# Moving the x preparation one token further ahead and reordering the Vector, Scalar and Sync steps of the pipelined expert MLP

A Trainium2 kernel in raw Bass, reviewed for correctness before it was run.

## The reference

~~~python
import numpy as np
import jax
import jax.numpy as jnp
def _softmax(x, axis=-1):
    return jax.nn.softmax(x, axis=axis)
def _gelu(x):
    return jax.nn.gelu(x, approximate=True)
def _silu(x):
    return jax.nn.silu(x)
def _sigmoid(x):
    return jax.nn.sigmoid(x)
def _layernorm(x, axis=-1, eps=1e-05):
    m = jnp.mean(x, axis=axis, keepdims=True)
    v = jnp.var(x, axis=axis, keepdims=True)
    return (x - m) / jnp.sqrt(v + eps)
def _scatter_add(tgt, idx, src, axis=0):
    return tgt.at[idx].add(src)
def _segment_sum(src, seg, n):
    return jax.ops.segment_sum(src, seg, n)
kernel_name = 'mk_cond_seq_d2_seqx_r2_309a82'
def setup_inputs(seed: int=0):
    np.random.seed(seed)
    _w = jnp.asarray
    def _rec_inputs():
        import jax
        import jax.numpy as jnp
        _rk = jax.random.key(seed)
        x = -0.0002928 + 1 * jax.random.normal(jax.random.fold_in(_rk, 1), (128, 128, 512), jnp.float32)
        _lenS = 128 - jax.random.randint(jax.random.fold_in(_rk, 7), (128,), 0, max(1, 128 // 4) + 1, jnp.int32)
        _lenS2 = 128 - jax.random.randint(jax.random.fold_in(_rk, 8), (128,), 0, max(1, 128 // 4) + 1, jnp.int32)
        itok_B_0_7 = jax.random.randint(jax.random.fold_in(_rk, 11), (128,), 0, 8, jnp.int32)
        condB_theta = jax.random.uniform(jax.random.fold_in(_rk, 12), (128,), jnp.float32, 0.0, 0.983423)
        condB_phi = jax.random.uniform(jax.random.fold_in(_rk, 13), (128,), jnp.float32, 0.0, 0.961312)
        return (x, itok_B_0_7, condB_theta, condB_phi)
    x, itok_B_0_7, condB_theta, condB_phi = _rec_inputs()
    def _L0_cond_setup():
        import jax, jax.numpy as jnp
        import numpy as np
        E, H, I = (8, 512, 2048)
        B, S = (4, 512)
        LN_EPS = 1e-12
        key = jax.random.key(seed)
        ks = jax.random.split(key, 8)
        x = jax.random.normal(ks[0], (B, S, H), dtype=jnp.float32)
        expert_idx = jax.random.randint(ks[1], (B,), 0, E, dtype=jnp.int64)
        Wi = jax.random.normal(ks[2], (E, H, I), dtype=jnp.float32) * 0.02
        bi = jnp.zeros((E, I), dtype=jnp.float32)
        Wo = jax.random.normal(ks[3], (E, I, H), dtype=jnp.float32) * 0.02
        bo = jnp.zeros((E, H), dtype=jnp.float32)
        gamma = jnp.ones((E, H), dtype=jnp.float32)
        beta = jnp.zeros((E, H), dtype=jnp.float32)
        return {'input_tensor': x, 'expert_idx': expert_idx, 'Wi': Wi, 'bi': bi, 'Wo': Wo, 'bo': bo, 'gamma': gamma, 'beta': beta}
    _L0_cond_all = _L0_cond_setup()
    _L0_cond_in = {k: v for k, v in _L0_cond_all.items() if k in ('Wi', 'bi', 'Wo', 'bo', 'gamma', 'beta')}
    del _L0_cond_all
    def _L1_cond_setup():
        import jax, jax.numpy as jnp
        import numpy as np
        key = jax.random.key(seed)
        k1, k2, k3 = jax.random.split(key, 3)
        B, N, D = (16, 2048, 512)
        embeddings = jax.random.normal(k1, (B, N, D), dtype=jnp.float32)
        theta = jax.random.uniform(k2, (B,), dtype=jnp.float32)
        phi = jax.random.uniform(k3, (B,), dtype=jnp.float32)
        return {'embeddings': embeddings, 'theta': theta, 'phi': phi}
    _L1_cond_all = _L1_cond_setup()
    _L1_cond_in = {k: v for k, v in _L1_cond_all.items() if k in ()}
    del _L1_cond_all
    return {'x': x, 'itok_B_0_7': itok_B_0_7, 'condB_theta': condB_theta, 'condB_phi': condB_phi, 'L0_cond_Wi': _L0_cond_in['Wi'], 'L0_cond_bi': _L0_cond_in['bi'], 'L0_cond_Wo': _L0_cond_in['Wo'], 'L0_cond_bo': _L0_cond_in['bo'], 'L0_cond_gamma': _L0_cond_in['gamma'], 'L0_cond_beta': _L0_cond_in['beta']}
def reference(x, itok_B_0_7, condB_theta, condB_phi, L0_cond_Wi, L0_cond_bi, L0_cond_Wo, L0_cond_bo, L0_cond_gamma, L0_cond_beta):
    import jax
    import jax.numpy as jnp
    def _L0_cond_ref(input_tensor, expert_idx, Wi, bi, Wo, bo, gamma, beta):
        import jax, jax.numpy as jnp
        import numpy as np
        E, H, I = (8, 512, 2048)
        B, S = (4, 512)
        LN_EPS = 1e-12
        Wi_b = Wi[expert_idx]
        bi_b = bi[expert_idx]
        Wo_b = Wo[expert_idx]
        bo_b = bo[expert_idx]
        g_b = gamma[expert_idx]
        be_b = beta[expert_idx]
        h = jax.nn.gelu(jnp.einsum('bsh,bhi->bsi', input_tensor, Wi_b) + bi_b[:, None, :], approximate=False)
        o = jnp.einsum('bsi,bih->bsh', h, Wo_b) + bo_b[:, None, :]
        r = o + input_tensor
        mu = jnp.mean(r, axis=-1, keepdims=True)
        var = jnp.mean(jnp.square(r - mu), axis=-1, keepdims=True)
        y = (r - mu) * jax.lax.rsqrt(var + LN_EPS)
        return y * g_b[:, None, :] + be_b[:, None, :]
    def _L1_cond_ref(embeddings, theta, phi):
        import jax, jax.numpy as jnp
        import numpy as np
        B, N, D = embeddings.shape
        e = embeddings.reshape(B, N, D // 4, 4)
        ct = jnp.cos(theta)[:, None, None]
        st = jnp.sin(theta)[:, None, None]
        cp = jnp.cos(phi)[:, None, None]
        sp = jnp.sin(phi)[:, None, None]
        x0, x1, x2, x3 = (e[..., 0], e[..., 1], e[..., 2], e[..., 3])
        out = jnp.stack([x0 * ct + x1 * st, -x0 * st + x1 * ct, x2 * cp + x3 * sp, -x2 * sp + x3 * cp], axis=-1)
        return out.reshape(B, N, D)
    x = _L0_cond_ref(x, itok_B_0_7, L0_cond_Wi, L0_cond_bi, L0_cond_Wo, L0_cond_bo, L0_cond_gamma, L0_cond_beta)
    x = _L1_cond_ref(x, condB_theta, condB_phi)
    return x
_drawn_inputs = setup_inputs
def setup_inputs(seed=0):
    import zlib
    import numpy as np
    out = dict(_drawn_inputs(seed))
    spreads = {'L0_cond_bi': (0.0, 0.1),
     'L0_cond_bo': (0.0, 0.1),
     'L0_cond_gamma': (1.0, 0.2),
     'L0_cond_beta': (0.0, 0.1)}
    factors = {}
    for name, (base, spread) in spreads.items():
        noise = np.random.default_rng([zlib.crc32(name.encode()), seed]).standard_normal(out[name].shape)
        drawn = base * np.exp(spread * noise) if base else spread * noise
        out[name] = jnp.asarray(drawn.astype(out[name].dtype))
    for name, factor in factors.items():
        out[name] = (out[name] * factor).astype(out[name].dtype)
    return out
~~~

## The kernel before

This version passed the check below.

~~~python
import concourse.bass as bass
from concourse import mybir
from contextlib import ExitStack
F32 = mybir.dt.float32
F16 = mybir.dt.float16
I32 = mybir.dt.int32
ALU = mybir.AluOpType
ACT = mybir.ActivationFunctionType
AX = mybir.AxisListType
ADD_LANES = bass.bass_isa.ReduceOp.add
P = 128
BANK = 512
LN_EPS = 1e-12
EXP1 = 1 << 23
EXP2 = 1 << 24
SCALE, INVERSE, BOUND = 204, 50, 65
SCALE_F, INVERSE_F = 268, -14
TWO_PI_PARTS = (6.28125, 0.0019350051879882812, 3.0199159819567e-07)
TO_INTEGER = 1.5 * 2.0 ** 23
BELOW_PI = 3.1415925
class Steps:
    def __init__(self, engine, sem):
        self.engine, self.sem, self.n = engine, sem, 0
    def step(self, ins):
        ins.then_inc(self.sem, 1)
        self.n += 1
        self.engine.wait_ge(self.sem, self.n)
    def clear(self):
        self.engine.sem_clear(self.sem)
        self.n = 0
def expert_mlp_rotate_kernel(nc, x, itok, theta, phi, Wi, bi, Wo, bo, gamma, beta, out):
    S, T, H = x.shape
    E, _, I = Wi.shape
    KH, KI = H // P, I // P
    NB = I // BANK
    GC = KI // NB
    Q = 4
    QN = H * I // P // Q
    XB = 6
    HB = 2
    WO_SPLIT = 2
    assert T == P and S == P and H == BANK and E % 2 == 0 and NB == Q == KH
    ctx = ExitStack()
    with ctx:
        def sb(name, shape, dt=F32):
            return ctx.enter_context(nc.sbuf_tensor(name, shape, dt))
        def pb(name, shape, dt=F32):
            return ctx.enter_context(nc.psum_tensor(name, shape, dt))
        def sem(name):
            return ctx.enter_context(nc.semaphore(name))
        wi16 = sb("wi16", [P, 2, 2, KH, I], F16)
        wo16 = sb("wo16", [P, 2, 2, KI, H], F16)
        staged = sb("staged", [P, 2, QN])
        bi_all = sb("bi_all", [P, 2, I])
        bgb_all = sb("bgb_all", [P, 2, 3, H])
        hid = sb("hid", [P, I])
        h16 = sb("h16", [P, HB, 2, BANK], F16)
        hT16 = sb("hT16", [P, NB, 2, GC, P], F16)
        xbuf = sb("xbuf", [P, XB, H])
        x16 = sb("x16", [P, 2, H], F16)
        xT16 = sb("xT16", [P, 2, 2, KH, P], F16)
        y = sb("y", [P, H])
        turned = sb("turned", [P, H])
        rot = sb("rot", [P, S, 8])
        tab = sb("tab", [1, 3 * S + 2 * E + 1], I32)
        BATCH, RANK, BUF, EXPERT, BEFORE = 0, S, 2 * S, 3 * S, 3 * S + E
        tok = sb("tok", [P, 7])
        SS, SX, ZS, TM, TB = (tok[:, j:j + 1] for j in range(5))
        HSCALE = [tok[:, j:j + 1] for j in (5, 6)]
        inv = sb("inv", [P, XB, 2])
        ISX, ISH = range(2)
        ex = sb("ex", [P, 2, 4])
        IWI, AWI, NBI, IWO = range(4)
        wscale = sb("wscale", [P, 2])
        ln = sb("ln", [P, 16])
        consts = sb("consts", [P, 6], I32)
        pool_s = sb("pool_s", [P, 4])
        boot_ss = sb("boot_ss", [P, 2 * Q + 2])
        z_ps = pb("z_ps", [P, NB, BANK])
        o_ps = pb("o_ps", [P, 2, BANK])
        sq_ps = pb("sq_ps", [P, BANK])
        boot_ps = pb("boot_ps", [P, BANK])
        keys_i = hid[:, 0:129].bitcast(I32)
        iota_i = hid[:, 132:261].bitcast(I32)
        keys_e = hid[:, 264:393]
        keys_k = hid[:, 396:525]
        iota_f = hid[:, 528:657]
        less = hid[:, 660:788]
        onehot = hid[:, 792:920]
        onehot_r = hid[:, 924:924 + E]
        after_r = hid[:, 940:940 + E + 1]
        ones = hid[:, 960:961]
        cols = hid[:, 964:980]
        angle = hid[:, 980:1010]
        spread = hid[:, 1024:1024 + 4 * P]
        s_idx = sem("s_idx")
        s_angin = sem("s_angin")
        s_iota = sem("s_iota")
        s_pool = sem("s_pool")
        s_dve = sem("s_dve")
        s_act = sem("s_act")
        s_ang = sem("s_ang")
        s_sin = sem("s_sin")
        s_less = sem("s_less")
        s_rankp = sem("s_rankp")
        s_onehot = sem("s_onehot")
        s_tabp = sem("s_tabp")
        s_tables = sem("s_tables")
        s_braw = [sem(f"s_braw{i}") for i in range(2 * Q)]
        s_bsq = sem("s_bsq")
        s_bsqp = sem("s_bsqp")
        s_bsum = sem("s_bsum")
        s_bscale = sem("s_bscale")
        s_bhi = sem("s_bhi")
        s_blo = sem("s_blo")
        s_bpool = sem("s_bpool")
        s_bias = [sem(f"s_bias{i}") for i in range(2)]
        s_bgb = [sem(f"s_bgb{i}") for i in range(2)]
        s_bbias = sem("s_bbias")
        s_stage = [sem(f"s_stage{i}") for i in range(2)]
        s_wi = sem("s_wi")
        s_wo = sem("s_wo")
        s_x = [sem(f"s_x{i}") for i in range(2)]
        s_y = sem("s_y")
        s_sq = sem("s_sq")
        s_sx = sem("s_sx")
        s_xT = sem("s_xT")
        s_xhi = sem("s_xhi")
        s_xlo = sem("s_xlo")
        s_g1 = sem("s_g1")
        s_z = sem("s_z")
        s_gelu = sem("s_gelu")
        s_hT = [sem(f"s_hT{i}") for i in range(NB)]
        s_hhi = sem("s_hhi")
        s_hlo = [sem(f"s_hlo{i}") for i in range(NB)]
        s_g2 = sem("s_g2")
        s_res = sem("s_res")
        s_ln = sem("s_ln")
        s_done = sem("s_done")
        block = ctx.enter_context(nc.Block())
        def slot_value(engine, table, s, top, least=0):
            return engine.value_load(tab[0:1, bass.ds(s + table, 1)], min_val=least, max_val=top)
        def pipeline(engine, iteration):
            iteration(1, 1)
            iteration(2, 0)
            with engine.Fori(1, (S - 4) // 2) as i:
                iteration(i * 2 + 1, 1, True)
                iteration(i * 2 + 2, 0, True)
            for s in range(S - 3, S + 2):
                iteration(s, s % 2)
        def there(s, d, inner):
            return inner or 0 <= s + d < S
        def wi_quarter(e, q):
            return Wi[bass.ds(e, 1), q * P:(q + 1) * P, :].rearrange("e p n -> p (e n)")
        def wo_quarter(e, q):
            rows = slice(q * GC * P, (q + 1) * GC * P)
            return Wo[bass.ds(e, 1), rows, :].rearrange("e (c p) n -> p (e c) n", p=P)
        def by_rows(region):
            return region.rearrange("p (c n) -> p c n", n=H)
        def load_bi(queue, e, b, landed):
            queue.dma_start(bi_all[:, b, :], bi[bass.ds(e, 1), :].broadcast_to([P, I])).then_inc(landed, 16)
        def load_bgb(queue, e, b, landed):
            for j, v in enumerate((bo, gamma, beta)):
                queue.dma_start(bgb_all[:, b, j, :], v[bass.ds(e, 1), :].broadcast_to([P, H])).then_inc(landed, 16)
        @block.sync
        def _(sp):
            sp.dma_start(keys_i[:, 0:S], itok.partition_broadcast(P)).then_inc(s_idx, 16)
            sp.dma_start(keys_i[:, S:S + 1], itok.rearrange("(p o) -> p o", o=1)).then_inc(s_idx, 16)
            sp.dma_start(angle[:, 0:1], theta.rearrange("(p o) -> p o", o=1)).then_inc(s_angin, 16)
            sp.dma_start(angle[:, 1:2], phi.rearrange("(p o) -> p o", o=1)).then_inc(s_angin, 16)
            sp.wait_ge(s_tables, 1)
            e0 = slot_value(sp, EXPERT, 0, E - 1)
            raw = wi16[:, 1].rearrange("p a k n -> p (a k n)").bitcast(F32)
            for q in range(Q):
                sp.dma_start(raw[:, q * QN:(q + 1) * QN], wi_quarter(e0, q)).then_inc(s_braw[q], 16)
            load_bi(sp, e0, 0, s_bbias)
            load_bgb(sp, e0, 0, s_bbias)
            def transpose_x(k):
                sp.wait_ge(s_xlo, 1)
                sp.sem_clear(s_xlo)
                sp.dma_start_transpose(xT16[:, k].rearrange("p a k t -> p (a k) t"),
                                       x16[:].rearrange("p a n -> p (a n)")).then_inc(s_xT, 16)
            def transpose_h(n):
                sp.wait_ge(s_hlo[n], 1)
                sp.sem_clear(s_hlo[n])
                sp.dma_start_transpose(hT16[:, n].rearrange("p a c t -> p (a c) t"),
                                       h16[:, n % HB].rearrange("p a t -> p (a t)")).then_inc(s_hT[n], 16)
            def iteration(s, k, inner=False):
                if there(s, -1, inner):
                    transpose_h(NB - 1)
                if there(s, 1, inner):
                    transpose_x(1 - k)
                if there(s, 0, inner):
                    for n in range(NB - 1):
                        transpose_h(n)
            iteration(-1, 1)
            iteration(0, 0)
            pipeline(sp, iteration)
        @block.gpsimd
        def _(pool):
            g = nc.gpsimd
            chain = Steps(pool, s_pool)
            g.iota(iota_i[:, 0:S], [[1, S]], base=0, channel_multiplier=0)
            g.iota(iota_i[:, S:S + 1], [[1, 1]], base=0, channel_multiplier=1)
            for j, c in enumerate((EXP2, EXP1, SCALE * EXP1, INVERSE * EXP1, (INVERSE + 30) * EXP1,
                                   BOUND * EXP1)):
                last = g.memset(consts[:, j:j + 1], c)
            last.then_inc(s_iota, 1)
            def scale_of(ss, scale_out, outs, chain):
                c = consts
                chain.step(g.tensor_tensor(pool_s[:, 1:2].bitcast(I32), ss.bitcast(I32), c[:, 0:1], ALU.divide))
                chain.step(g.tensor_tensor(pool_s[:, 2:3].bitcast(I32), pool_s[:, 1:2].bitcast(I32), c[:, 1:2], ALU.mult))
                t = pool_s[:, 2:3].bitcast(I32)
                if scale_out is not None:
                    chain.step(g.tensor_tensor(scale_out.bitcast(I32), c[:, 2:3], t, ALU.subtract))
                for o, j in outs:
                    chain.step(g.tensor_tensor(o.bitcast(I32), t, c[:, j:j + 1], ALU.add))
            def scales(what, ss, b, chain):
                col = lambda k: ex[:, b, k:k + 1]
                if what == "wi":
                    scale_of(ss, wscale[:, 0:1], [(col(IWI), 3), (col(AWI), 4)], chain)
                elif what == "wo":
                    scale_of(ss, wscale[:, 1:2], [(col(IWO), 3)], chain)
                else:
                    scale_of(ss, None, [(col(NBI), 5)], chain)
            def boot_matrix(m):
                pool.wait_ge(s_bsum, m + 1)
                chain.step(g.partition_all_reduce(pool_s[:, 0:1], boot_ss[:, 2 * Q + m:2 * Q + m + 1], P, ADD_LANES))
                scales(("wi", "wo")[m], pool_s[:, 0:1], 0, chain)
                g.engine_nop().then_inc(s_bscale, 1)
            def boot_bias():
                pool.wait_ge(s_bbias, 64)
                for n in range(NB):
                    piece = bi_all[:, 0, n * BANK:(n + 1) * BANK]
                    chain.step(g.tensor_tensor((y if n else turned)[:], piece, piece, ALU.mult))
                    if n:
                        chain.step(g.tensor_tensor(turned[:], turned[:], y[:], ALU.add))
                w = BANK // 2
                while w:
                    chain.step(g.tensor_tensor(turned[:, 0:w], turned[:, 0:w], turned[:, w:2 * w], ALU.add))
                    w //= 2
                scales("bi", turned[:, 0:1], 0, chain)
                g.engine_nop().then_inc(s_bscale, 1)
            PIECE = 512
            def fold(acc):
                w = QN // 2
                while w:
                    chain.step(g.tensor_tensor(acc[:, 0:w], acc[:, 0:w], acc[:, w:2 * w], ALU.add))
                    w //= 2
                return acc[:, 0:1]
            def split(hi, lo, raw, scale):
                chain.step(g.tensor_scalar(hi, raw, scale, 1.0, ALU.mult, ALU.mult))
                chain.step(g.tensor_scalar(raw, raw, scale, 1.0, ALU.mult, ALU.mult))
                chain.step(g.tensor_tensor(lo, raw, hi, ALU.subtract))
            flat = lambda w, b: w[:, b].rearrange("p a k n -> p (a k n)")
            acc0 = flat(wo16, 0).bitcast(F32)[:, Q * QN // 2:Q * QN // 2 + QN]
            first_raw = flat(wi16, 1).bitcast(F32)[:, 0:QN]
            pool.wait_ge(s_braw[0], 16)
            chain.step(g.tensor_tensor(acc0, first_raw, first_raw, ALU.mult))
            chain.step(g.tensor_copy(boot_ss[:, 0:1], fold(acc0)))
            g.engine_nop().then_inc(s_bsqp, 1)
            boot_matrix(0)
            boot_bias()
            boot_matrix(1)
            for q in range(WO_SPLIT, Q):
                pool.wait_ge(s_braw[Q + q], 16)
                for at in range(q * QN, (q + 1) * QN, PIECE):
                    p = slice(at, at + PIECE)
                    split(flat(wo16, 0)[:, p], flat(wo16, 0)[:, Q * QN + at:Q * QN + at + PIECE],
                          flat(wo16, 1).bitcast(F32)[:, p], wscale[:, 1:2])
                g.engine_nop().then_inc(s_bpool, 1)
            pool.wait_ge(s_blo, Q + WO_SPLIT)
            g.engine_nop().then_inc(s_wo, 1)
            def rank(r, b):
                chain.clear()
                boot = r == 1
                e = slot_value(pool, EXPERT, r, E - 1)
                before = None if boot else slot_value(pool, BEFORE, r - 1, S, 1)
                def stage(j):
                    m, q = j // (2 * Q), j % Q
                    to = staged[:, j % 2, :]
                    if m == 0:
                        pool.dma_start(to, wi_quarter(e, q)).then_inc(s_stage[j % 2], 16)
                    else:
                        pool.dma_start(by_rows(to), wo_quarter(e, q)).then_inc(s_stage[j % 2], 16)
                def quarter(j):
                    pool.wait_ge(s_stage[j % 2], ((r - 1) * 2 * Q + j // 2 + 1) * 16)
                    return staged[:, j % 2, :]
                def used(j):
                    if j + 2 < 4 * Q:
                        stage(j + 2)
                stage(0)
                stage(1)
                j = 0
                for m, w in enumerate((wi16, wo16)):
                    hi = w[:, b, 0].rearrange("p k n -> p (k n)")
                    lo = w[:, b, 1].rearrange("p k n -> p (k n)")
                    room = lo.bitcast(F32)
                    acc, sq = room[:, 0:QN], room[:, QN:2 * QN]
                    for q in range(Q):
                        raw = quarter(j)
                        if j == 0 and not boot:
                            pool.wait_ge(s_res, before)
                        if j == 2 * Q and not boot:
                            pool.wait_ge(s_ln, before)
                        for at in range(0, QN, PIECE):
                            p = slice(at, at + PIECE)
                            to = (acc if q == 0 else sq)[:, p]
                            chain.step(g.tensor_tensor(to, raw[:, p], raw[:, p], ALU.mult))
                            if q:
                                chain.step(g.tensor_tensor(acc[:, p], acc[:, p], sq[:, p], ALU.add))
                        used(j)
                        if j == 0:
                            load_bi(pool, e, b, s_bias[b])
                        if j == 2 * Q:
                            load_bgb(pool, e, b, s_bgb[b])
                        j += 1
                    fold(acc)
                    chain.step(g.partition_all_reduce(pool_s[:, 0:1], acc[:, 0:1], P, ADD_LANES))
                    scales(("wi", "wo")[m], pool_s[:, 0:1], b, chain)
                    if m == 0:
                        pool.wait_ge(s_bias[b], (r + 1) // 2 * 16)
                        chain.step(g.tensor_tensor(acc, bi_all[:, b, :], bi_all[:, b, :], ALU.mult))
                        fold(acc)
                        scales("bi", acc[:, 0:1], b, chain)
                    for q in range(Q):
                        raw = quarter(j)
                        for at in range(0, QN, PIECE):
                            p, o = slice(at, at + PIECE), slice(q * QN + at, q * QN + at + PIECE)
                            split(hi[:, o], lo[:, o], raw[:, p], wscale[:, m:m + 1])
                        used(j)
                        j += 1
                    if m == 1:
                        pool.wait_ge(s_bgb[b], (r + 1) // 2 * 48)
                    g.engine_nop().then_inc((s_wi, s_wo)[m], 1)
            for r in range(1, E):
                rank(r, r % 2)
        @block.scalar
        def _(act):
            a = nc.scalar
            chain = Steps(act, s_act)
            def load_x(s, k, b):
                act.dma_start(xbuf[:, bass.ds(s % XB, 1), :].rearrange("p a n -> p (a n)"),
                              x[bass.ds(b, 1), :, :].rearrange("a t n -> t (a n)")).then_inc(s_x[k], 16)
            def x_of(s):
                return xbuf[:, bass.ds(s % XB, 1), :].rearrange("p a n -> p (a n)")
            def fetch_x(s, k):
                b = slot_value(act, BATCH, s, S - 1)
                if not isinstance(s, int) or s >= XB:
                    act.wait_ge(s_done, s - XB + 1)
                load_x(s, k, b)
            def sum_x(s, k):
                act.wait_ge(s_x[k], 16)
                act.sem_clear(s_x[k])
                a.activation(sq_ps[:], x_of(s), ACT.Square, accum_out=SS).then_inc(s_sq, 1)
            def hi_x(s):
                act.wait_ge(s_sx, 1)
                act.sem_clear(s_sx)
                a.activation(x16[:, 0, :], x_of(s), ACT.Copy, scale=SX).then_inc(s_xhi, 1)
            def gelu_bank(s, k, n):
                hb = hid[:, n * BANK:(n + 1) * BANK]
                act.wait_ge(s_z, s * NB + n + 1)
                a.activation(hb, hb, ACT.Gelu).then_inc(s_gelu, 1)
                act.wait_ge(s_gelu, s * NB + n + 1)
                if n >= HB:
                    act.wait_ge(s_hT[n - HB], (s + 1) * 16)
                elif not isinstance(s, int) or s >= 1:
                    act.wait_ge(s_hT[n - HB + NB], s * 16)
                a.activation(h16[:, n % HB, 0, :], hb, ACT.Copy, scale=HSCALE[k]).then_inc(s_hhi, 1)
            def store(s):
                b = slot_value(act, BATCH, s, S - 1)
                act.wait_ge(s_done, s + 1)
                act.dma_start(out[bass.ds(b, 1), :, :].rearrange("a t n -> t (a n)"), y[:]).then_inc(s_y, 16)
            def iteration(s, k, inner=False):
                ahead, here = there(s, 1, inner), there(s, 0, inner)
                if there(s, 2, inner):
                    fetch_x(s + 2, k)
                if ahead:
                    sum_x(s + 1, 1 - k)
                if here:
                    gelu_bank(s, k, 0)
                if ahead:
                    hi_x(s + 1)
                if here:
                    for n in range(1, NB):
                        gelu_bank(s, k, n)
                if there(s, -2, inner):
                    store(s - 2)
            raws = [w[:, 1].rearrange("p a k n -> p (a k n)").bitcast(F32) for w in (wi16, wo16)]
            his = [w[:, 0, 0].rearrange("p k n -> p (k n)") for w in (wi16, wo16)]
            drop = his[1].bitcast(F32)[:, 0:QN]
            def squares(m, q):
                act.wait_ge(s_braw[m * Q + q], 16)
                n = m * Q + q
                chain.step(a.activation(drop, raws[m][:, q * QN:(q + 1) * QN], ACT.Square,
                                        accum_out=boot_ss[:, n:n + 1]))
                a.nop().then_inc(s_bsq, 1)
            def hi_parts(m):
                act.wait_ge(s_bscale, (1, 3)[m])
                for q in range((Q, WO_SPLIT)[m]):
                    c = slice(q * QN, (q + 1) * QN)
                    a.activation(his[m][:, c], raws[m][:, c], ACT.Copy,
                                 scale=wscale[:, m:m + 1]).then_inc(s_bhi, 1)
            act.wait_ge(s_tables, 1)
            load_x(0, 0, slot_value(act, BATCH, 0, S - 1))
            act.wait_ge(s_tables, 2)
            e0 = slot_value(act, EXPERT, 0, E - 1)
            fetch_x(1, 1)
            sum_x(0, 0)
            squares(0, 1)
            hi_x(0)
            squares(0, 2)
            squares(0, 3)
            for q in range(Q):
                act.dma_start(by_rows(raws[1][:, q * QN:(q + 1) * QN]),
                              wo_quarter(e0, q)).then_inc(s_braw[Q + q], 16)
            act.wait_ge(s_ang, 1)
            a.activation(angle[:, 20:24], angle[:, 16:20], ACT.Sin).then_inc(s_sin, 1)
            hi_parts(0)
            for q in range(Q):
                squares(1, q)
            iteration(0, 0)
            hi_parts(1)
            pipeline(act, iteration)
            act.wait_ge(s_y, 16 * S)
        @block.vector
        def _(dve):
            v = nc.vector
            chain = Steps(dve, s_dve)
            step = chain.step
            step(v.memset(ones, 1.0))
            dve.wait_ge(s_idx, 32)
            dve.wait_ge(s_iota, 1)
            step(v.tensor_copy(keys_e, keys_i))
            step(v.tensor_copy(iota_f, iota_i))
            step(v.tensor_scalar(keys_k, keys_e, 0.0, float(E), ALU.is_lt, ALU.mult))
            step(v.tensor_tensor(keys_e, keys_e, keys_k, ALU.add))
            step(v.tensor_scalar(keys_e, keys_e, 0.0, E - 1.0, ALU.max, ALU.min))
            step(v.scalar_tensor_tensor(out=keys_k, in0=keys_e, scalar=float(S), in1=iota_f, op0=ALU.mult, op1=ALU.add))
            least = cols[0:1, 5:7].bitcast(I32)
            step(v.tensor_reduce(cols[0:1, 5:6], keys_k[0:1, 0:S], AX.X, ALU.min))
            step(v.tensor_copy(least[:, 1:2], cols[0:1, 5:6]))
            step(v.tensor_scalar(tab[0:1, EXPERT:EXPERT + 1], least[:, 1:2], S.bit_length() - 1, None, ALU.logical_shift_right))
            v.tensor_scalar(tab[0:1, BATCH:BATCH + 1], least[:, 1:2], S - 1, None, ALU.bitwise_and).then_inc(s_tables, 1)
            pos, start, first, rank, fe = (cols[:, j:j + 1] for j in range(5))
            e_col, k_col, i_col = keys_e[:, S:S + 1], keys_k[:, S:S + 1], iota_f[:, S:S + 1]
            step(v.tensor_scalar(less, keys_k[:, 0:S], k_col, None, ALU.is_lt))
            step(v.reduce_sum(pos, less, AX.X))
            step(v.tensor_scalar(less, keys_e[:, 0:S], e_col, None, ALU.is_lt))
            step(v.reduce_sum(start, less, AX.X))
            step(v.tensor_tensor(first, pos, start, ALU.is_equal))
            step(v.tensor_tensor(fe, first, e_col, ALU.mult))
            step(v.tensor_scalar(onehot, iota_f[:, 0:S], pos, None, ALU.is_equal))
            v.tensor_scalar(less, keys_e[:, 0:S], e_col, None, ALU.is_gt).then_inc(s_less, 1)
            dve.wait_ge(s_rankp, 1)
            step(v.tensor_copy(rank, boot_ps[:, 0:1]))
            step(v.tensor_scalar(onehot_r, iota_f[:, 0:E], rank, None, ALU.is_equal))
            step(v.tensor_scalar(after_r, iota_f[:, 0:E + 1], rank, None, ALU.is_gt))
            v.engine_nop().then_inc(s_onehot, 1)
            dve.wait_ge(s_tabp, 1)
            v.tensor_copy(tab[0:1, BATCH + 1:BATCH + S], boot_ps[0:1, 1:S])
            v.tensor_copy(tab[0:1, EXPERT + 1:EXPERT + E], boot_ps[0:1, 2 * S + 1:2 * S + E])
            v.tensor_copy(tab[0:1, BEFORE:BEFORE + E + 1], boot_ps[0:1, 3 * S:3 * S + E + 1])
            step(v.tensor_copy(tab[0:1, RANK:RANK + S], boot_ps[0:1, S:2 * S]))
            step(v.tensor_scalar(tab[0:1, BUF:BUF + S], tab[0:1, RANK:RANK + S], 1, None, ALU.bitwise_and))
            v.engine_nop().then_inc(s_tables, 1)
            def row(tile, b, cols=slice(None)):
                cols = cols if isinstance(cols, tuple) else (cols,)
                return tile[(slice(None), bass.ds(b, 1), *cols)].rearrange("p a n -> p (a n)")
            def as_int(ap):
                return ap.bitcast(I32)
            def scale_x(s):
                dve.wait_ge(s_sq, s + 1)
                if not isinstance(s, int) or s >= 1:
                    dve.wait_ge(s_xhi, s)
                step(v.tensor_scalar(as_int(TM), as_int(SS), 24, None, ALU.logical_shift_right))
                step(v.tensor_scalar(as_int(row(inv, s % XB, slice(ISX, ISX + 1))), as_int(TM),
                                     float(EXP1), float(INVERSE * EXP1), ALU.mult, ALU.add))
                step(v.tensor_scalar(as_int(SX), as_int(TM), float(-EXP1), float(SCALE * EXP1),
                                     ALU.mult, ALU.add))
                v.engine_nop().then_inc(s_sx, 1)
            def scale_h(s, k, b):
                isx = row(inv, s % XB, slice(ISX, ISX + 1))
                ish = row(inv, s % XB, slice(ISH, ISH + 1))
                of = lambda k: row(ex, b, slice(k, k + 1))
                step(v.tensor_scalar(TB, isx, of(AWI), of(NBI), ALU.mult, ALU.add))
                step(v.tensor_scalar(as_int(TM), as_int(TB), 23, None, ALU.logical_shift_right))
                step(v.tensor_scalar(as_int(HSCALE[k]), as_int(TM), float(-EXP1), float(SCALE_F * EXP1), ALU.mult, ALU.add))
                step(v.tensor_scalar(as_int(ish), as_int(TM), float(EXP1), float(INVERSE_F * EXP1), ALU.mult, ALU.add))
                step(v.tensor_scalar(ZS, isx, of(IWI), None, ALU.mult))
            def z_bank(s, n, b):
                dve.wait_ge(s_g1, s * NB + n + 1)
                hb = slice(n * BANK, (n + 1) * BANK)
                v.scalar_tensor_tensor(out=hid[:, hb], in0=z_ps[:, n, :], scalar=ZS,
                                       in1=row(bi_all, b, hb), op0=ALU.mult, op1=ALU.add).then_inc(s_z, 1)
            def lo_x(s):
                dve.wait_ge(s_xhi, s + 1)
                v.scalar_tensor_tensor(out=x16[:, 1, :], in0=row(xbuf, s % XB), scalar=SX, in1=x16[:, 0, :],
                                       op0=ALU.mult, op1=ALU.subtract).then_inc(s_xlo, 1)
            def lo_group(s, k, n):
                hb = slice(n * BANK, (n + 1) * BANK)
                dve.wait_ge(s_hhi, s * NB + n + 1)
                v.scalar_tensor_tensor(out=h16[:, n % HB, 1, :], in0=hid[:, hb], scalar=HSCALE[k], in1=h16[:, n % HB, 0, :],
                                       op0=ALU.mult, op1=ALU.subtract).then_inc(s_hlo[n], 1)
            os, mean, var, t, rstd = ln[:, 0:1], ln[:, 1:2], ln[:, 2:3], ln[:, 3:4], ln[:, 4:5]
            def residual(s, k, b):
                dve.wait_ge(s_g2, s + 1)
                step(v.tensor_scalar(os, row(inv, s % XB, slice(ISH, ISH + 1)), row(ex, b, slice(IWO, IWO + 1)), None, ALU.mult))
                xr = row(xbuf, s % XB)
                v.scalar_tensor_tensor(out=xr, in0=o_ps[:, k, :], scalar=os, in1=xr, op0=ALU.mult, op1=ALU.add).then_inc(s_res, 1)
            def moments(s, b):
                xr = row(xbuf, s % XB)
                dve.wait_ge(s_res, s + 1)
                step(v.tensor_tensor(xr, xr, row(bgb_all, b, (0, slice(None))), ALU.add))
                step(v.bn_stats(ln[:, 8:14], xr))
                step(v.bn_aggr(ln[:, 1:3], ln[:, 8:14]))
                step(v.tensor_scalar(var, var, LN_EPS, None, ALU.add))
            def root():
                step(v.tensor_scalar(as_int(t), as_int(var), 1, None, ALU.logical_shift_right))
                step(v.tensor_scalar(as_int(rstd), as_int(t), -1.0, float(0x5F3759DF), ALU.mult, ALU.add))
                for _ in range(3):
                    step(v.tensor_scalar(t, rstd, rstd, var, ALU.mult, ALU.mult))
                    step(v.tensor_scalar(t, t, -0.5, 1.5, ALU.mult, ALU.add))
                    step(v.tensor_scalar(rstd, rstd, t, None, ALU.mult))
            def normalise(s, b):
                xr = row(xbuf, s % XB)
                step(v.scalar_tensor_tensor(out=xr, in0=xr, scalar=mean, in1=row(bgb_all, b, (1, slice(None))), op0=ALU.subtract, op1=ALU.mult))
                v.scalar_tensor_tensor(out=xr, in0=xr, scalar=rstd, in1=row(bgb_all, b, (2, slice(None))), op0=ALU.mult, op1=ALU.add).then_inc(s_ln, 1)
            quads = lambda ap: ap.rearrange("p (d f) -> p d f", f=4)
            pairs = lambda ap: ap.rearrange("p (d f) -> p d f", f=2)
            def rotate_products(s, inner):
                table = lambda k: rot[:, bass.ds(s, 1), k:k + 4].to_broadcast([P, H // 4, 4])
                xr = row(xbuf, s % XB)
                dve.wait_ge(s_ln, s + 1)
                step(v.tensor_tensor(quads(turned[:]), quads(xr), table(4), ALU.mult))
                if inner or s >= 1:
                    dve.wait_ge(s_y, s * 16)
                step(v.tensor_tensor(quads(y[:]), quads(xr), table(0), ALU.mult))
            def rotate_sums():
                step(v.tensor_tensor(pairs(y[:])[:, :, 0], pairs(y[:])[:, :, 0], pairs(turned[:])[:, :, 1], ALU.add))
                v.tensor_tensor(pairs(y[:])[:, :, 1], pairs(y[:])[:, :, 1], pairs(turned[:])[:, :, 0], ALU.add).then_inc(s_done, 1)
            def iteration(s, k, inner=False):
                chain.clear()
                ahead, here = there(s, 1, inner), there(s, 0, inner)
                back, last = there(s, -1, inner), there(s, -2, inner)
                b = r = b2 = None
                if here and not inner and s == 0:
                    b, r = 0, 0
                elif here:
                    b, r = slot_value(dve, BUF, s, 1), slot_value(dve, RANK, s, E - 1)
                if last:
                    b2 = slot_value(dve, BUF, s - 2, 1)
                    residual(s - 2, k, b2)
                if here:
                    dve.wait_ge(s_wi, r + 1)
                    scale_h(s, k, b)
                if last:
                    moments(s - 2, b2)
                if here:
                    z_bank(s, 0, b)
                if ahead:
                    scale_x(s + 1)
                if back:
                    lo_group(s - 1, 1 - k, NB - 1)
                if last:
                    root()
                    normalise(s - 2, b2)
                if here:
                    z_bank(s, 1, b)
                if ahead:
                    lo_x(s + 1)
                if here:
                    lo_group(s, k, 0)
                if last:
                    rotate_products(s - 2, inner)
                if here:
                    z_bank(s, 2, b)
                    lo_group(s, k, 1)
                if last:
                    rotate_sums()
                if here:
                    z_bank(s, 3, b)
                    lo_group(s, k, 2)
            raws = [w[:, 1].rearrange("p a k n -> p (a k n)").bitcast(F32) for w in (wi16, wo16)]
            his = [w[:, 0, 0].rearrange("p k n -> p (k n)") for w in (wi16, wo16)]
            los = [w[:, 0, 1].rearrange("p k n -> p (k n)") for w in (wi16, wo16)]
            def total(m):
                dve.wait_ge(s_bsq, (Q - 1, 2 * Q - 1)[m])
                if m == 0:
                    dve.wait_ge(s_bsqp, 1)
                step(v.reduce_sum(boot_ss[:, 2 * Q + m:2 * Q + m + 1], boot_ss[:, m * Q:(m + 1) * Q], AX.X))
                v.engine_nop().then_inc(s_bsum, 1)
            def lo_parts(m):
                for q in range((Q, WO_SPLIT)[m]):
                    c = slice(q * QN, (q + 1) * QN)
                    dve.wait_ge(s_bhi, m * Q + q + 1)
                    v.scalar_tensor_tensor(out=los[m][:, c], in0=raws[m][:, c], scalar=wscale[:, m:m + 1],
                                           in1=his[m][:, c], op0=ALU.mult, op1=ALU.subtract).then_inc(s_blo, 1)
                dve.wait_ge(s_blo, (Q, Q + WO_SPLIT)[m])
            scale_x(0)
            lo_x(0)
            dve.wait_ge(s_angin, 32)
            turns, r = angle[:, 4:6], angle[:, 8:10]
            step(v.tensor_scalar(turns, angle[:, 0:2], 1.0 / 6.283185307179586, TO_INTEGER, ALU.mult, ALU.add))
            step(v.tensor_scalar(turns, turns, -TO_INTEGER, None, ALU.add))
            step(v.tensor_copy(r, angle[:, 0:2]))
            for part in TWO_PI_PARTS:
                step(v.scalar_tensor_tensor(out=r, in0=turns, scalar=-part, in1=r, op0=ALU.mult, op1=ALU.add))
            step(v.tensor_scalar(angle[:, 18:20], r, BELOW_PI, -BELOW_PI, ALU.min, ALU.max))
            step(v.scalar_tensor_tensor(out=r, in0=angle[:, 18:20], scalar=-1.0, in1=angle[:, 18:20],
                                        op0=ALU.mult, op1=ALU.max))
            v.tensor_scalar(angle[:, 16:18], r, -1.0, 1.5707963267948966, ALU.mult, ALU.add).then_inc(s_ang, 1)
            total(0)
            dve.wait_ge(s_sin, 1)
            for j in range(4):
                step(v.tensor_copy(spread[:, j * P:(j + 1) * P], angle[:, 20 + j:21 + j].to_broadcast([P, P])))
            v.engine_nop().then_inc(s_onehot, 1)
            lo_parts(0)
            v.engine_nop().then_inc(s_wi, 1)
            dve.wait_ge(s_tabp, 2)
            for col, src, sign in ((0, 0, 1), (1, 0, 1), (2, 1, 1), (3, 1, 1), (4, 2, -1), (5, 2, 1), (6, 3, -1), (7, 3, 1)):
                step(v.tensor_scalar(rot[:, :, col], o_ps[:, 0, src * S:(src + 1) * S], float(sign), None, ALU.mult))
            total(1)
            dve.wait_ge(s_bscale, 2)
            iteration(0, 0)
            lo_parts(1)
            pipeline(dve, iteration)
        @block.tensor
        def _(pe):
            t = nc.tensor
            fe, first, rank = cols[:, 4:5], cols[:, 2:3], cols[:, 3:4]
            pe.wait_ge(s_less, 1)
            t.matmul(boot_ps[:, 0:1], less, first, start=True, stop=True).then_inc(s_rankp, 1)
            pe.wait_ge(s_onehot, 1)
            t.matmul(boot_ps[0:1, 0:S], iota_f[:, S:S + 1], onehot, start=True, stop=True)
            t.matmul(boot_ps[0:1, S:2 * S], rank, onehot, start=True, stop=True)
            t.matmul(boot_ps[0:1, 2 * S:2 * S + E], fe, onehot_r, start=True, stop=True)
            t.matmul(boot_ps[0:1, 3 * S:3 * S + E + 1], ones, after_r, start=True, stop=True).then_inc(s_tabp, 1)
            pe.wait_ge(s_tables, 2)
            PASSES = ((1, 0), (0, 1), (0, 0))
            def first_product_by_quarters():
                for k in range(KH):
                    pe.wait_ge(s_blo, k + 1)
                    for n in range(NB):
                        cs = slice(n * BANK, (n + 1) * BANK)
                        for a, w in PASSES:
                            last = t.matmul(z_ps[:, n, :], xT16[:, 0, a, k, :], wi16[:, 0, w, k, cs],
                                            start=(k == 0 and (a, w) == PASSES[0]),
                                            stop=(k == KH - 1 and (a, w) == PASSES[-1]))
                        if k == KH - 1:
                            last.then_inc(s_g1, 1)
            def first_product(s, j, n, b):
                pe.wait_ge(s_z, (s - 1) * NB + n + 1)
                cs = slice(n * BANK, (n + 1) * BANK)
                for k in range(KH):
                    for a, w in PASSES:
                        last = t.matmul(z_ps[:, n, :], xT16[:, j, a, k, :], wi16[:, bass.ds(b, 1), w, k, cs],
                                        start=(k == 0 and (a, w) == PASSES[0]),
                                        stop=(k == KH - 1 and (a, w) == PASSES[-1]))
                last.then_inc(s_g1, 1)
            def wait_boot_wo(q):
                if q < WO_SPLIT:
                    pe.wait_ge(s_blo, Q + q + 1)
                else:
                    pe.wait_ge(s_bpool, q - WO_SPLIT + 1)
            def second_product(s, j, n, b):
                pe.wait_ge(s_hT[n], (s + 1) * 16)
                for c in range(GC):
                    for a, w in PASSES:
                        last = t.matmul(o_ps[:, j, :], hT16[:, n, a, c, :], wo16[:, bass.ds(b, 1), w, n * GC + c, :],
                                        start=(n == 0 and c == 0 and (a, w) == PASSES[0]),
                                        stop=(n == NB - 1 and c == GC - 1 and (a, w) == PASSES[-1]))
                if n == NB - 1:
                    last.then_inc(s_g2, 1)
            def iteration(s, k, inner=False):
                back, here = there(s, -1, inner), there(s, 0, inner)
                boot = not inner and s == 1
                b = b1 = r1 = None
                if back:
                    b1 = slot_value(pe, BUF, s - 1, 1)
                    if not boot:
                        r1 = slot_value(pe, RANK, s - 1, E - 1)
                if here:
                    b, r = slot_value(pe, BUF, s, 1), slot_value(pe, RANK, s, E - 1)
                    pe.wait_ge(s_xT, (s + 1) * 16)
                    pe.wait_ge(s_wi, r + 1)
                for n in range(NB):
                    if here:
                        first_product(s, k, n, b)
                    if boot:
                        wait_boot_wo(n)
                    elif back and n == 0:
                        pe.wait_ge(s_wo, r1 + 1)
                        if inner or s >= 3:
                            pe.wait_ge(s_res, s - 2)
                    if back:
                        second_product(s - 1, 1 - k, n, b1)
            pe.wait_ge(s_onehot, 2)
            for j in range(4):
                last = t.matmul(o_ps[:, 0, j * S:(j + 1) * S], spread[:, j * P:(j + 1) * P], onehot, start=True, stop=True)
            last.then_inc(s_tabp, 1)
            pe.wait_ge(s_xT, 16)
            first_product_by_quarters()
            pipeline(pe, iteration)
_INS = ["x", "itok_B_0_7", "condB_theta", "condB_phi", "L0_cond_Wi", "L0_cond_bi", "L0_cond_Wo",
        "L0_cond_bo", "L0_cond_gamma", "L0_cond_beta"]
def kernel(**inputs):
    import numpy as np
    import concourse.bacc as bacc
    from concourse import mybir as mb
    from concourse.bass_utils import run_bass_kernel_spmd
    nc = bacc.Bacc("TRN2", target_bir_lowering=False, num_devices=1,
                   dynamic_dma_scratch_size=1024)
    arrays, args = {}, []
    for name in _INS:
        a = np.ascontiguousarray(inputs[name])
        arrays[f"in_{name}"] = a
        args.append(nc.dram_tensor(f"in_{name}", a.shape, mb.dt.from_np(a.dtype), kind="ExternalInput").ap())
    shape = arrays["in_x"].shape
    args.append(nc.dram_tensor("out", shape, mb.dt.float32, kind="ExternalOutput").ap())
    expert_mlp_rotate_kernel(nc, *args)
    result = run_bass_kernel_spmd(nc, [arrays], core_ids=[0])
    return result.results[0]["out"]
~~~

## The change

The change takes the scaling and fp16 splitting of the next token block off the critical path. ScalarE sums and rounds x two iterations ahead. VectorE forms the low half at the top of the iteration, and SP transposes x before the last hidden bank. VectorE also issues the low halves of the hidden banks earlier, so that the second product's transposes start sooner. The boot sequence is extended to prepare token 1 before the pipeline begins.

~~~diff
--- before.py
+++ after.py
@@ -185,12 +185,12 @@
                 sp.sem_clear(s_hlo[n])
                 sp.dma_start_transpose(hT16[:, n].rearrange("p a c t -> p (a c) t"),
                                        h16[:, n % HB].rearrange("p a t -> p (a t)")).then_inc(s_hT[n], 16)
             def iteration(s, k, inner=False):
+                if there(s, 1, inner):
+                    transpose_x(1 - k)
                 if there(s, -1, inner):
                     transpose_h(NB - 1)
-                if there(s, 1, inner):
-                    transpose_x(1 - k)
                 if there(s, 0, inner):
                     for n in range(NB - 1):
                         transpose_h(n)
             iteration(-1, 1)
@@ -356,10 +356,12 @@
             def hi_x(s):
                 act.wait_ge(s_sx, 1)
                 act.sem_clear(s_sx)
                 a.activation(x16[:, 0, :], x_of(s), ACT.Copy, scale=SX).then_inc(s_xhi, 1)
-            def gelu_bank(s, k, n):
+            def gelu_bank(s, k, n, ahead):
                 hb = hid[:, n * BANK:(n + 1) * BANK]
+                if ahead and n == NB - 1:
+                    act.wait_ge(s_xT, (s + 2) * 16)
                 act.wait_ge(s_z, s * NB + n + 1)
                 a.activation(hb, hb, ACT.Gelu).then_inc(s_gelu, 1)
                 act.wait_ge(s_gelu, s * NB + n + 1)
                 if n >= HB:
@@ -371,20 +373,18 @@
                 b = slot_value(act, BATCH, s, S - 1)
                 act.wait_ge(s_done, s + 1)
                 act.dma_start(out[bass.ds(b, 1), :, :].rearrange("a t n -> t (a n)"), y[:]).then_inc(s_y, 16)
             def iteration(s, k, inner=False):
-                ahead, here = there(s, 1, inner), there(s, 0, inner)
-                if there(s, 2, inner):
-                    fetch_x(s + 2, k)
+                ahead, here = there(s, 2, inner), there(s, 0, inner)
+                if there(s, 3, inner):
+                    fetch_x(s + 3, 1 - k)
                 if ahead:
-                    sum_x(s + 1, 1 - k)
+                    sum_x(s + 2, k)
                 if here:
-                    gelu_bank(s, k, 0)
+                    for n in range(NB):
+                        gelu_bank(s, k, n, ahead)
                 if ahead:
-                    hi_x(s + 1)
-                if here:
-                    for n in range(1, NB):
-                        gelu_bank(s, k, n)
+                    hi_x(s + 2)
                 if there(s, -2, inner):
                     store(s - 2)
             raws = [w[:, 1].rearrange("p a k n -> p (a k n)").bitcast(F32) for w in (wi16, wo16)]
             his = [w[:, 0, 0].rearrange("p k n -> p (k n)") for w in (wi16, wo16)]
@@ -406,18 +406,22 @@
             act.wait_ge(s_tables, 2)
             e0 = slot_value(act, EXPERT, 0, E - 1)
             fetch_x(1, 1)
             sum_x(0, 0)
+            fetch_x(2, 0)
             squares(0, 1)
             hi_x(0)
             squares(0, 2)
             squares(0, 3)
+            sum_x(1, 1)
             for q in range(Q):
                 act.dma_start(by_rows(raws[1][:, q * QN:(q + 1) * QN]),
                               wo_quarter(e0, q)).then_inc(s_braw[Q + q], 16)
             act.wait_ge(s_ang, 1)
             a.activation(angle[:, 20:24], angle[:, 16:20], ACT.Sin).then_inc(s_sin, 1)
             hi_parts(0)
+            act.wait_ge(s_xT, 16)
+            hi_x(1)
             for q in range(Q):
                 squares(1, q)
             iteration(0, 0)
             hi_parts(1)
@@ -547,31 +551,31 @@
                 if here and not inner and s == 0:
                     b, r = 0, 0
                 elif here:
                     b, r = slot_value(dve, BUF, s, 1), slot_value(dve, RANK, s, E - 1)
+                if ahead:
+                    lo_x(s + 1)
                 if last:
                     b2 = slot_value(dve, BUF, s - 2, 1)
                     residual(s - 2, k, b2)
+                if back:
+                    lo_group(s - 1, 1 - k, NB - 1)
                 if here:
                     dve.wait_ge(s_wi, r + 1)
                     scale_h(s, k, b)
                 if last:
                     moments(s - 2, b2)
                 if here:
                     z_bank(s, 0, b)
-                if ahead:
-                    scale_x(s + 1)
-                if back:
-                    lo_group(s - 1, 1 - k, NB - 1)
+                if here:
+                    lo_group(s, k, 0)
                 if last:
                     root()
                     normalise(s - 2, b2)
                 if here:
                     z_bank(s, 1, b)
-                if ahead:
-                    lo_x(s + 1)
-                if here:
-                    lo_group(s, k, 0)
+                if there(s, 2, inner):
+                    scale_x(s + 2)
                 if last:
                     rotate_products(s - 2, inner)
                 if here:
                     z_bank(s, 2, b)
@@ -610,8 +614,9 @@
             step(v.scalar_tensor_tensor(out=r, in0=angle[:, 18:20], scalar=-1.0, in1=angle[:, 18:20],
                                         op0=ALU.mult, op1=ALU.max))
             v.tensor_scalar(angle[:, 16:18], r, -1.0, 1.5707963267948966, ALU.mult, ALU.add).then_inc(s_ang, 1)
             total(0)
+            scale_x(1)
             dve.wait_ge(s_sin, 1)
             for j in range(4):
                 step(v.tensor_copy(spread[:, j * P:(j + 1) * P], angle[:, 20 + j:21 + j].to_broadcast([P, P])))
             v.engine_nop().then_inc(s_onehot, 1)
~~~

## The check

The check is the build for the chip, then a run in the instruction-level simulator with its race detector on. The run must end, and the outputs must be finite and agree with the reference within bounds. The ways it can end:

A. it passes
B. a data race: two accesses to the same memory (SBUF, PSUM or DRAM) that nothing orders, a PSUM bank conflict among them
C. a semaphore race: a wait that different increments can meet, or an increment or clear that is not ordered with a wait and can change what the wait sees
D. deadlock or hang: instructions wait on each other for ever, whether the build finds the cycle, the simulator stops, or the run times out
E. NaN or inf turns up in an output or on the way
F. wrong values: finite, but they differ from the reference by more than the check allows
G. a read of memory that was never written or still holds another tile's data, or an access out of bounds
H. the build refuses the kernel: no space, an operand or instruction that the hardware rules do not allow, or a check of the builder such as low-precision accumulation
I. the chip stops the program with an error

## The review, before the run

Notation: in iteration s, PE runs first(s,0), second(s-1,0), first(s,1), second(s-1,1), and so on. It signals only `s_g1` after each first product and `s_g2` after second(·,3).

**x path**
- `SS`: `sum_x(s+2)` follows `hi_x(s+1)`, which waited for `s_sx` from `scale_x(s+1)`. That also orders `sq_ps`. Safe.
- `SX`: `scale_x(s+2)` waits `s_xhi >= s+2`. `lo_x(s+1)` comes earlier on the same engine, and the `step` waits inside `scale_x(s+2)`, before its write of `SX`, cover it. Safe.
- `x16`: `hi_x(s+2)` comes after `act.wait_ge(s_xT, (s + 2) * 16)`, so transpose s+1 has landed. Boot has `act.wait_ge(s_xT, 16)` before `hi_x(1)`. Safe.
- `s_xT`: only one x transpose is in flight at a time, for the same reason, so no partial increments mix. The clears of `s_xlo` and `s_sx` precede the next increment.
- `xT16`: transpose_x(s+1) overwrites the slot of s-1. `lo_x(s+1)` follows `z_bank(s-1,3)`, which waited for first(s-1,3). Safe.
- `xbuf`: `fetch_x(s+3)` waits `s_done >= s-2`, and the slot's old owner is s-3. `s_x` parities match: fetch 3 and sum 3 both use index 1. The loop's last s is 124, which fetches 127. `inv` has six slots, which is enough.

**Progress**
- `lo_x(s+1)` needs `hi_x(s+1)` from the end of ScalarE's iteration s-1. That needs `scale_x(s+1)` from VectorE's iteration s-1. There is no cycle.
- `gelu(s,3)` needs transpose_x(s+1), which SP now issues first.
- `residual(s-2)` stays ahead of the `s_wi` wait, and Pool signals `s_wi` before it waits on `s_ln`.
- In boot, total(0), `scale_x(1)`, Sin, `hi_parts(0)`, `hi_x(1)` and `squares(1,q)` run in a consistent order.
- In the tail, token 127 is rounded in iteration 125 and transposed in 126.

**Hidden path**
- `h16`: the gelu banks wait on `s_hT` of the bank two before, as earlier. Safe.
- `hid`: each `z_bank(s,n)` follows `lo_group(s-1,n)`, and the `step` waits of `scale_h(s)` between them cover it. Safe.
- `z_ps` and `o_ps`: the waits on `s_z` and `s_res` are untouched.

**hT16, the least trusted place**
The buffer has one copy per bank n and no token parity. `transpose_h(n)` for s overwrites what second(s-1,n) reads. SP waits only for `s_hlo[n]`, so the protection must come from where VectorE places `lo_group(s,n)`.
- n=1 follows `z_bank(s,2)`. That waits for first(s,2), which PE issues after second(s-1,1). The Trainium skill (TensorE: Matmul & The Clock Gate) says matmuls complete in program order. Covered.
- n=2 follows `z_bank(s,3)`. Covered.
- n=3 runs in iteration s+1 after `residual(s-1)`, which waits `s_g2 >= s`. Covered.
- n=0 used to follow `z_bank(s,1)`, whose wait `s_g1 >= 4s+2` covers second(s-1,0). It now follows only `z_bank(s, 0, b)`, with `s_g1 >= 4s+1`. PE issues second(s-1,0) after that increment.

Other routes do not close the n=0 gap. `gelu(s,0)` waits for `s_z` and `s_hT[2] >= 16s`. SP's earlier waits are `s_xlo` and `s_hlo[3]`. `s_g2` is known only up to s-1, which means second(s-2). Nothing says that second(s-1,0) has finished reading `hT16[:, 0]`.

With s=1: `z_bank(1,0)` needs `s_g1 >= 5`, then `lo_group(1,0)` and `transpose_h(0)` write `hT16[:, 0]`. PE's twelve matmuls of second(0,0) come after increment 5 and are covered only by increment 6. Gelu, copy and low half delay the DMA by time alone. The pair is unordered on every trip from s=1.

Shapes, dtypes, PSUM space and numerics are unchanged.

A 6%, B 85%, C 2%, D 3%, E 0.5%, F 2%, G 0.5%, H 0.5%, I 0.5%

Forecast: B

## The result

The version failed with a data race.

~~~text
RaceCondition: Single-core race (core 0)
WRITE(hT16) without proper synchronization with prior op READ(hT16) which is PE instruction #70, but this WRITE is only synchronized with PE instructions through #69. The current op is SDMA packets on HWDGE queue of SP (qSPDynamicHW) engines 0,1,2,3,4,5,6,7,8,9,10,11,12,13,14,15 (#19 on engine 0).
Prior Instruction I-6269 :  PE Matmult out=[dt.float32@o_ps_set:[[1024, 128], [1, 512]]] in=[dt.float16@wo16_set:R[PE_tmp_6267][[32768, 128], [1, 512]], dt.float16@hT16_set+512:[[4096, 128], [1, 128]]] start_tensor_calc=True stop_tensor_calc=False tile_size=(128, 128) tile_position=(0, 0) 
Current Instruction I-121 :  SP DmaTransposeAnt out=[dt.float16@hT16_set:[[4096, 128], [128, 8], [1, 128]]] in=[dt.float16@h16_set:[[2048, 128], [1, 1024]]] tile_src_rows=16 tile_src_cols=128  update:S[s_hT0]+=16
~~~

## The repair

A later version passed the same check. Against the failing version:

~~~diff
--- before.py
+++ after.py
@@ -557,8 +557,6 @@
                 if last:
                     b2 = slot_value(dve, BUF, s - 2, 1)
                     residual(s - 2, k, b2)
-                if back:
-                    lo_group(s - 1, 1 - k, NB - 1)
                 if here:
                     dve.wait_ge(s_wi, r + 1)
                     scale_h(s, k, b)
@@ -566,8 +564,8 @@
                     moments(s - 2, b2)
                 if here:
                     z_bank(s, 0, b)
-                if here:
-                    lo_group(s, k, 0)
+                if back:
+                    lo_group(s - 1, 1 - k, NB - 1)
                 if last:
                     root()
                     normalise(s - 2, b2)
@@ -575,6 +573,8 @@
                     z_bank(s, 1, b)
                 if there(s, 2, inner):
                     scale_x(s + 2)
+                if here:
+                    lo_group(s, k, 0)
                 if last:
                     rotate_products(s - 2, inner)
                 if here:
~~~

## Which parts matter

Each of these was run through the same check:

- only the part of the repair at lines 560 to 561 (from `if back:`) of the failing version: deadlocked ("DeadlockException: Deadlock detected! / simulate(): machine quiescent with 12 timeline(s) still parked — deadlock: /   core 0 I-10242: parked on DeviceAcquire { device: Engine { engine: Pool, component: WAIT_STAGE }, role: OTHER, parts: DeviceParts { mask: 65535, mode: 0 } }")
- only the part of the repair at lines 569 to 570 (from `if here:`) of the failing version: deadlocked ("DeadlockException: Deadlock detected! / simulate(): machine quiescent with 10 timeline(s) still parked — deadlock: /   core 0 I-105: parked on SemWait { wait: SyncWait { sync_type: semaphore, id: 153, ant_name: Some("s_hlo0"), wait_mode: sem_ge_imm, wait_value: Some(1), wait_reg: None }, receive_overhead_ns: 0 }")
- only the part of the repair at lines 578 to 578 (from `if last:`) of the failing version: failed with a data race ("RaceCondition: Single-core race (core 0) / WRITE(h16) without proper synchronization with prior op READ(h16) that updates s_hT0 to 16, but this WRITE only waited on s_hT0 >= 0. The prior op is SDMA packets on HWDGE queue of SP (qSPDynamicHW) engines 0,1,2,3,4,5,6,7,8,9,10,11,12,13,14,15 (#14 on engine 0). / Prior Instruction I-106 :  SP DmaTransposeAnt out=[dt.float16@hT16_set:[[4096, 128], [128, 8], [1, 128]]] in=[dt.float16@h16_set:[[2048, 128], [1, 1024]]] tile_src_rows=16 tile_src_cols=128  update:S[s_hT0]+=16")
- the repair without its part at lines 560 to 561 (from `if back:`) of the failing version: failed with a data race ("RaceCondition: Single-core race (core 0) / WRITE(h16) without proper synchronization with prior op READ(h16) that updates s_hT3 to 16, but this WRITE only waited on s_hT3 >= 0. The prior op is SDMA packets on HWDGE queue of SP (qSPDynamicHW) engines 0,1,2,3,4,5,6,7,8,9,10,11,12,13,14,15 (#18 on engine 0). / Prior Instruction I-118 :  SP DmaTransposeAnt out=[dt.float16@hT16_set+3072:[[4096, 128], [128, 8], [1, 128]]] in=[dt.float16@h16_set+1024:[[2048, 128], [1, 1024]]] tile_src_rows=16 tile_src_cols=128  update:S[s_hT3]+=16")
- the repair without its part at lines 569 to 570 (from `if here:`) of the failing version: failed with a data race ("RaceCondition: Single-core race (core 0) / WRITE(h16) without proper synchronization with prior op READ(h16) that updates s_hT0 to 16, but this WRITE only waited on s_hT0 >= 0. The prior op is SDMA packets on HWDGE queue of SP (qSPDynamicHW) engines 0,1,2,3,4,5,6,7,8,9,10,11,12,13,14,15 (#14 on engine 0). / Prior Instruction I-106 :  SP DmaTransposeAnt out=[dt.float16@hT16_set:[[4096, 128], [128, 8], [1, 128]]] in=[dt.float16@h16_set:[[2048, 128], [1, 1024]]] tile_src_rows=16 tile_src_cols=128  update:S[s_hT0]+=16")
- the repair without its part at lines 578 to 578 (from `if last:`) of the failing version: deadlocked ("DeadlockException: Deadlock detected! / simulate(): machine quiescent with 10 timeline(s) still parked — deadlock: /   core 0 I-105: parked on SemWait { wait: SyncWait { sync_type: semaphore, id: 153, ant_name: Some("s_hlo0"), wait_mode: sem_ge_imm, wait_value: Some(1), wait_reg: None }, receive_overhead_ns: 0 }")

## Why

**The fault.** The change moves `lo_group(s, k, 0)` in VectorE's iteration. It used to follow `z_bank(s, 1, b)`; now it follows `z_bank(s, 0, b)`. `hT16` holds one copy per hidden bank, so `transpose_h(0)` for token s overwrites what `second_product(s - 1, ..., 0)` reads. In `transpose_h(0)` SP waits only for `s_hlo[0]`, and its earlier waits are on VectorE's increments too. What orders the transpose after PE's reads must therefore come through VectorE, before it increments `s_hlo[0]`.

PE's order in iteration s is first(s,0), second(s-1,0), first(s,1). `z_bank` waits with `dve.wait_ge(s_g1, s * NB + n + 1)`. For n=0 that is 4s+1, reached at the end of first(s,0). The first count that covers second(s-1,0) is 4s+2, the wait for n=1.

**The message.**
- The prior operand `hT16_set+512` is bank 0, a=1, c=0. With `start_tensor_calc=True` it is the opening matmul of a second product.
- Counting matmuls only, PE issues 1 for ranks, 4 for tables, 4 for `spread`, 48 for the first product of token 0 and 12 for first(1,0), or 69 in all. The next is the first matmul of second(0,0). "#70" and "through #69" fit, if the tool numbers matmuls from one.
- SP's trips give h0, h1, h2 of token 0, then x of token 2, h3 of token 0, h0 of token 1. In the part runs, where SP's code is the same, the first h0 is I-106 (#14) and h3 is I-118 (#18). I-121 (#19) is then `transpose_h(0)` of s=1.

So `z_bank(1, 0)` passes at `s_g1` = 5. VectorE forms the low half and SP starts the transpose, while second(0,0) is ordered only before increment 6.

**The repair.** By reading, two edits cure the race: the deletion of `lo_group(s, k, 0)` at lines 569 to 570, and its return after `scale_x(s + 2)`. There it again follows `z_bank(s, 1, b)`. This is an ordering through semaphores and PE's program order, not a silenced check.

The other move takes `lo_group(s - 1, 1 - k, NB - 1)` back behind `z_bank(s, 0, b)`. By reading, the reported race does not need it. In its early place it follows `residual(s - 2, k, b2)`, whose `s_g2` wait covers the last reads of bank 3.

**The part runs.** Each part alone, and each pair, leaves some `lo_group` call missing or duplicated:
- Only 560 to 561: bank 3's call is gone, and the run deadlocks. By reading, SP then waits on `s_hlo[3]`, which nothing increments; the printed line names only a parked Pool instruction.
- Only 569 to 570, or all but 578: bank 0's call is gone. SP's I-105 waits on `s_hlo0`, which nothing increments any more.
- Only 578, or all but 569 to 570: bank 0's call stands twice. By reading, the writer is the second call, which nothing orders after I-106's read of `h16`.
- All but 560 to 561: bank 3's call stands twice, with the same race against I-118.

These failures are new ones made by the cuts. They show that the three parts must go together as cut. They do not separate the bank 0 move from the bank 3 move, because lines 569 to 570 carry half of each.

**Not settled.** Moving only bank 0's call and leaving bank 3's early call in place was not run. The rest of the change (x two tokens ahead, SP's new order, the boot steps) stayed in the version that passed.

## On a chip

Yes, by the code: nothing orders the transpose after those reads, and from iteration 2 on PE can stall at `pe.wait_ge(s_wo, r1 + 1)` before second(s-1,0), so token s's hidden values could replace token s-1's in `hT16` bank 0 and give wrong sums; the `s_hT[0]` wait would still pass. The Trainium skill (Trainium Architecture — The Big Picture) says engines synchronise only through semaphores and that unsynchronised access to the same memory is a real hazard. Whether the overlap really happens depends on timing that no run shows.

## The review in hindsight

The review was right, in the letter and in the place. The deciding step was to list, for each bank n, which wait stands before `lo_group(s,n)`, and to set that beside PE's interleaved order. For n=0 this gave `s_g1 >= 4s+1` where 4s+2 is needed. It then ruled out the other routes (`s_hT[2]`, `s_xlo`, `s_hlo[3]`, `s_g2`) and named s=1 and second(0,0), which the counts in the message fit. Its finding that bank 3's early call is covered by `residual` is not contradicted by any run, but that call alone was not run.

One point can be added. "Gelu, copy and low half delay the DMA by time alone" is said of s=1, where PE does not wait on `s_wo`. From s=2 on, PE's wait on `s_wo` before second(s-1,0) can use up that delay altogether.

## What to carry to other kernels

When a step moves earlier within an engine's program, list every buffer whose reuse was safe only because the step stood behind another step's wait. Where the increment sits on a product's last matmul, a wait on it also covers the matmuls issued before that one, because matmuls complete in program order, and the move can give this cover up. Where a buffer has one copy per bank and no parity, compute for each bank the exact count that proves the previous reads are over, and check that a wait on the path to the overwrite reaches it.
